# A change to a kernel

A Trainium2 kernel in Tile for eight cores. Each change is traced through the code before it is run; then its result is given, and at the end why.

## The inputs

From the reference program:

~~~python
kernel_name = 'mk_adj_ffn_d1_adj_r2_a2bb0b'
_drawn_inputs = setup_float32
def setup_float32(seed: int=0):
    np.random.seed(seed)
    _w = jnp.asarray
    def _rec_inputs():
        import jax
        import jax.numpy as jnp
        _gk = jax.random.key(0)
        x = -0.0002928 + 1 * jax.random.normal(jax.random.fold_in(_gk, 1), (2048, 256), jnp.float32)
        _w = (1.0 + jnp.arange(2048, dtype=jnp.float32)) ** (-0.5)
        _w = _w / _w.mean()
        _pij = jnp.clip(0.00195312 * _w[:, None] * _w[None, :], 0.0, 1.0)
        _a = jax.random.uniform(jax.random.fold_in(_gk, 2), (2048, 2048)) < _pij
        _a = jnp.logical_or(_a, jnp.eye(2048, dtype=bool))
        _af = _a.astype(jnp.float32)
        _af = _af * jax.random.uniform(jax.random.fold_in(_gk, 3), (2048, 2048), jnp.float32, 0.05, 1)
        adj = _af
        return (x, adj)
    x, adj = _rec_inputs()
    def _L0_gnn_setup():
        import jax, jax.numpy as jnp
        import numpy as np
        N = 4096
        DIN = 256
        DOUT = 256
        key = jax.random.key(0)
        k1, k2, k3 = jax.random.split(key, 3)
        x = jax.random.normal(k1, (N, DIN), dtype=jnp.float32)
        adj = jax.random.uniform(k2, (N, N), dtype=jnp.float32)
        W = jax.random.normal(k3, (DIN, DOUT), dtype=jnp.float32) * (1.0 / np.sqrt(DIN))
        b = jnp.zeros((DOUT,), dtype=jnp.float32)
        return {'x': x, 'adj': adj, 'W': W, 'b': b}
    _L0_gnn_all = _L0_gnn_setup()
    _L0_gnn_in = {k: v for k, v in _L0_gnn_all.items() if k in ('W', 'b')}
    del _L0_gnn_all
    def _L0_ffn_setup():
        import jax, jax.numpy as jnp
        import numpy as np
        TOP_K = 2
        key = jax.random.key(0)
        ks = jax.random.split(key, 4)
        B, S, D, H, E = (2, 2048, 256, 1024, 8)
        scale_in = 1.0 / np.sqrt(D)
        scale_h = 1.0 / np.sqrt(H)
        return {'x': jax.random.normal(ks[0], (B, S, D), dtype=jnp.float32), 'gate_w': jax.random.normal(ks[1], (D, E), dtype=jnp.float32) * scale_in, 'gate_b': jnp.zeros((E,), dtype=jnp.float32), 'w1': jax.random.normal(ks[2], (E, D, H), dtype=jnp.float32) * scale_in, 'b1': jnp.zeros((E, H), dtype=jnp.float32), 'w2': jax.random.normal(ks[3], (E, H, D), dtype=jnp.float32) * scale_h, 'b2': jnp.zeros((E, D), dtype=jnp.float32)}
    _L0_ffn_all = _L0_ffn_setup()
    _L0_ffn_in = {k: v for k, v in _L0_ffn_all.items() if k in ('gate_w', 'gate_b', 'w1', 'b1', 'w2', 'b2')}
    del _L0_ffn_all
    return {'x': x, 'adj': adj, 'L0_gnn_W': _L0_gnn_in['W'], 'L0_gnn_b': _L0_gnn_in['b'], 'L0_ffn_gate_w': _L0_ffn_in['gate_w'], 'L0_ffn_gate_b': _L0_ffn_in['gate_b'], 'L0_ffn_w1': _L0_ffn_in['w1'], 'L0_ffn_b1': _L0_ffn_in['b1'], 'L0_ffn_w2': _L0_ffn_in['w2'], 'L0_ffn_b2': _L0_ffn_in['b2']}
def setup_float32(seed=0):
    import zlib
    import numpy as np
    out = dict(_drawn_inputs(seed))
    spreads = {'L0_gnn_b': (0.0, 0.1),
     'L0_ffn_gate_b': (0.0, 0.1),
     'L0_ffn_b1': (0.0, 0.296),
     'L0_ffn_b2': (0.0, 0.1)}
    factors = {}
    for name, (base, spread) in spreads.items():
        noise = np.random.default_rng([zlib.crc32(name.encode()), seed]).standard_normal(out[name].shape)
        drawn = base * np.exp(spread * noise) if base else spread * noise
        out[name] = jnp.asarray(drawn.astype(out[name].dtype))
    for name, factor in factors.items():
        out[name] = (out[name] * factor).astype(out[name].dtype)
    return out
def setup_inputs():
    return {k: jnp.asarray(v).astype(jnp.bfloat16) for k, v in setup_float32(0).items()}
~~~

## The kernel

This version passes the check below.

~~~python
import contextlib
import types
import concourse.bass as bass
import concourse.tile as tile
from concourse import mybir
from concourse.libnrt import PhysicalAddress, get_dma_mask_from_physical, logical_to_physical_core_id
F32 = mybir.dt.float32
BF = mybir.dt.bfloat16
ALU = mybir.AluOpType
ACTF = mybir.ActivationFunctionType
ENG = mybir.EngineType
P = 128
EPS = 1e-5
C = 104
BIG = 512.0
def input_shard_spec():
    return {"adj": (("core_a", "core_b", "hbm"), None)}
def kernel(tc, ins, outs):
    nc = tc.nc
    x, adj = ins["x"], ins["adj"]
    W, bg = ins["L0_gnn_W"], ins["L0_gnn_b"]
    gw, gb = ins["L0_ffn_gate_w"], ins["L0_ffn_gate_b"]
    w1, b1, w2, b2 = ins["L0_ffn_w1"], ins["L0_ffn_b1"], ins["L0_ffn_w2"], ins["L0_ffn_b2"]
    out = outs[0]
    groups = [list(range(8))]
    pid = nc.scalar.partition_id()
    def after(dma, inst):
        tc.add_manual_dep(dma.ins, inst.ins.name,
                          mybir.DependencyInfo(mybir.DependencyClass.Sync, mybir.DependencyReason.DATA),
                          reason="bulk load behind the exchange")
    def later(inst, first):
        tc.add_manual_dep(inst.ins, first.ins.name,
                          mybir.DependencyInfo(mybir.DependencyClass.NoSync, mybir.DependencyReason.DATA),
                          reason="issue order")
    with tc.sbuf_pool(name="const", bufs=1) as cp, tc.sbuf_pool(name="work", bufs=1) as wp, \
         tc.sbuf_pool(name="rot", bufs=2) as rp, tc.psum_pool(name="ps", bufs=1) as pp:
        def big(shape, dt, name):
            return pp.tile(shape, dt, name=name, tag="w", bufs=3)
        def small(shape, dt, name):
            return pp.tile(shape, dt, name=name, tag="s", bufs=1)
        with tc.manual_schedule(engines={ENG.PE, ENG.DVE, ENG.Activation}):
            cuts = [0, 768, 1280, 1792, 2048]
            adj_sb = [cp.tile([P, 2, cuts[k + 1] - cuts[k]], BF, name=f"adj_sb{k}") for k in range(4)]
            adj_v = adj[:, :].rearrange("(p c) j -> p c j", c=2)
            x_own = cp.tile([P, 2, 256], BF, name="x_own")
            xcuts = [0, 4, 6, 8]
            x_sb = [cp.tile([P, xcuts[k + 1] - xcuts[k], 2, 256], BF, name=f"x_sb{k}") for k in range(3)]
            W_sb = cp.tile([P, 2, 256], BF, name="W_sb")
            for k in range(4):
                nc.sync.dma_start(out=adj_sb[k][:], in_=adj_v[:, :, cuts[k]:cuts[k + 1]])
            nc.scalar.dma_start(out=x_own[:], in_=x[bass.ds(pid * 256, 256), :].rearrange("(p c) d -> p c d", c=2))
            x_v = x[:, :].rearrange("(r p c) d -> p r c d", r=8, c=2)
            w1_sb = cp.tile([P, 8, 2, 1024], BF, name="w1_sb")
            w2_sb = cp.tile([P, 8, 8, 256], BF, name="w2_sb")
            for k in range(3):
                if k == 2:
                    nc.sync.dma_start(out=W_sb[:], in_=W[:, :].rearrange("(c p) n -> p c n", p=P))
                x_load = nc.sync.dma_start(out=x_sb[k][:], in_=x_v[:, xcuts[k]:xcuts[k + 1]])
            idb = cp.tile([P, P], BF, name="idb")
            idf = cp.tile([P, P], F32, name="idf")
            tri = cp.tile([P, P], BF, name="tri")
            iota = cp.tile([P, C], F32, name="iota")
            ones_b = cp.tile([P, 256], BF, name="ones_b")
            eps_t = cp.tile([P, 1], F32, name="eps_t")
            junk = wp.tile([P, 4], F32, name="junk")
            own = cp.tile([P, 2, 256], BF, name="own")
            near = cp.tile([P, 2, 256], BF, name="near")
            far = [cp.tile([P, 6, 256], BF, name=f"far{c}") for c in range(2)]
            nc.vector.memset(ones_b[:], 1.0)
            nc.vector.memset(eps_t[:], EPS)
            bg_sb = cp.tile([P, 256], BF, name="bg_sb")
            b1_sb = cp.tile([P, P], BF, name="b1_sb")
            b2_sb = cp.tile([P, 256], BF, name="b2_sb")
            gate = cp.tile([P, 2, P], BF, name="gate")
            nc.vector.memset(bg_sb[:], 0.0)
            nc.vector.memset(b1_sb[:], 0.0)
            nc.vector.memset(b2_sb[:], 0.0)
            nc.vector.memset(gate[:], 0.0)
            nc.vector.memset(near[:], 0.0)
            for c in range(2):
                nc.vector.memset(far[c][:], 0.0)
            nc.scalar.activation(out=junk[:, 0:1], in_=eps_t[:], func=ACTF.Sqrt)
            nc.gpsimd.memset(idb[:], 0.0)
            nc.gpsimd.affine_select(out=idb[:], in_=idb[:], compare_op=ALU.not_equal, fill=1.0, base=0,
                                    pattern=[[-1, P]], channel_multiplier=1)
            nc.gpsimd.memset(idf[:], 0.0)
            nc.gpsimd.affine_select(out=idf[:], in_=idf[:], compare_op=ALU.not_equal, fill=1.0, base=0,
                                    pattern=[[-1, P]], channel_multiplier=1)
            nc.gpsimd.dma_start(out=bg_sb[0:1], in_=bg[:].unsqueeze(0))
            gw_sb = cp.tile([P, 2, 8], BF, name="gw_sb")
            nc.gpsimd.dma_start(out=gw_sb[:], in_=gw[:, :].rearrange("(c p) n -> p c n", p=P))
            gb_sb = cp.tile([P, 8], BF, name="gb_sb")
            nc.gpsimd.dma_start(out=gb_sb[:], in_=gb[:].partition_broadcast(P))
            nc.gpsimd.dma_start(out=b1_sb[0:64], in_=b1[:, :].rearrange("e (c p) -> (e c) p", p=P))
            nc.gpsimd.dma_start(out=b2_sb[0:8], in_=b2[:, :])
            mv = wp.tile([P, 2, 2], F32, name="mv")
            st = wp.tile([P, 2, 6], F32, name="st")
            rn = wp.tile([P, 3, 2], F32, name="rn")
            part = wp.tile([P, 2, 4], F32, name="part")
            sd = wp.tile([P, 2], F32, name="sd")
            junk3 = [[wp.tile([P, cuts[q + 1] - cuts[q]], BF, name=f"junk3_{c}{q}") for q in range(4)] for c in range(2)]
            rs = wp.tile([P, 2], F32, name="rs")
            junk2 = wp.tile([P, 768], BF, name="junk2")
            adjT = cp.tile([P, 16, 256], BF, name="adjT")
            warm = pp.tile([P, 512], F32, name="warm", tag="a0")
            nc.vector.memset(rn[:, 2], 1.0)
            def heat(n, into=None):
                for _ in range(n):
                    nc.tensor.matmul((into or warm)[:, 0:256], lhsT=ones_b[:, 0:P], rhs=ones_b[:], start=True, stop=True)
            tps = {}
            def flip(k0, n):
                for k in range(k0, k0 + n):
                    if k % 4 == 0:
                        tps[k // 4] = big([P, 4, 256], BF, "tp") if k < 12 else pp.tile([P, 4, 256], BF, name="tp", tag="y", bufs=2)
                    r, cj = k // 2, k % 2
                    q = max(i for i in range(4) if cuts[i] <= r * 256)
                    lo = r * 256 - cuts[q]
                    for ci in range(2):
                        nc.tensor.transpose(tps[k // 4][:, k % 4, ci * P:(ci + 1) * P], adj_sb[q][:, ci, lo + cj:lo + 256:2], idb[:])
            def rowsum(out, q, c):
                n = cuts[q + 1] - cuts[q]
                nc.vector.tensor_scalar(out=junk3[c][q][:], in0=adj_sb[q][:, c], scalar1=1.0, scalar2=0.0, op0=ALU.mult, op1=ALU.add,
                                        accum_out=out)
            def rowpart(q):
                n = cuts[q + 1] - cuts[q]
                rowsum(part[:, 0, q:q + 1], q, 0)
                nc.scalar.activation(out=junk2[:, 0:n], in_=adj_sb[q][:, 1], func=ACTF.Copy, accum_out=part[:, 1, q:q + 1])
            heat(13)
            flip(0, 6)
            rowpart(0)
            flip(6, 4)
            rowpart(1)
            for c in range(2):
                nc.vector.bn_stats(out=st[:, c], in_=x_own[:, c])
            for c in range(2):
                nc.vector.bn_aggr(out=mv[:, c], in_=st[:, c])
            flip(10, 4)
            rowpart(2)
            nc.scalar.activation(out=sd[:], in_=mv[:, :, 1], func=ACTF.Sqrt, bias=eps_t[:])
            flip(14, 2)
            for c in range(2):
                rowsum(part[:, c, 3:4], 3, c)
            nc.vector.tensor_reduce(out=rs[:], in_=part[:], axis=mybir.AxisListType.X, op=ALU.add)
            nc.vector.reciprocal(rn[:, 0], sd[:])
            posm = wp.tile([P, 2], F32, name="posm")
            pre = wp.tile([P, 2], F32, name="pre")
            sq = wp.tile([P, 2], F32, name="sq")
            dinv = wp.tile([P, 2], F32, name="dinv")
            rnm = wp.tile([P, 3, 2], F32, name="rnm")
            scal = wp.tile([P, 3, 2], F32, name="scal")
            nc.vector.tensor_scalar(out=pre[:], in0=rs[:], scalar1=1.2e-38, scalar2=None, op0=ALU.max)
            nc.vector.scalar_tensor_tensor(out=rn[:, 1], in0=mv[:, :, 0], scalar=-1.0, in1=rn[:, 0], op0=ALU.mult, op1=ALU.mult)
            nc.scalar.copy(adjT[:, 0:2], tps[0][:, 0:2])
            nc.scalar.activation(out=sq[:], in_=pre[:], func=ACTF.Sqrt)
            nc.scalar.copy(adjT[:, 2:4], tps[0][:, 2:4])
            nc.scalar.copy(adjT[:, 4:6], tps[1][:, 0:2])
            nc.vector.tensor_scalar(out=posm[:], in0=rs[:], scalar1=0.0, scalar2=None, op0=ALU.is_gt)
            nc.vector.tensor_tensor(out=rnm[:], in0=rn[:], in1=posm[:].unsqueeze(1).broadcast_to([P, 3, 2]), op=ALU.mult)
            nc.vector.reciprocal(dinv[:], sq[:])
            ready = nc.vector.tensor_tensor(out=scal[:], in0=rnm[:], in1=dinv[:].unsqueeze(1).broadcast_to([P, 3, 2]), op=ALU.mult)
            after(x_load, ready)
            for kind, e in [(k, e) for e in range(6) for k in "12"] + [("1", 6), ("1", 7), ("2", 6), ("2", 7)]:
                if kind == "1":
                    w_load = nc.sync.dma_start(out=w1_sb[:, e], in_=w1[e].rearrange("(c p) h -> p c h", p=P))
                else:
                    w_load = nc.sync.dma_start(out=w2_sb[:, e], in_=w2[e].rearrange("(c p) d -> p c d", p=P))
                later(w_load, x_load)
            ab = wp.tile([P, 8, 2, 2], F32, name="ab")
            with tc.collective(replica_groups=groups, shared_outs=[ab[:]], sems=1) as cc:
                cc.remote_dma_broadcast_einops(ab[:].rearrange("p r k c -> p r (k c)"), scal[:, 0:2].rearrange("p k c -> p (k c)"),
                                               remote_sem=cc.sems[0], repeat="R p f -> S p R f")
                cc.wait_inc(cc.sems[0], 16, acquire=[ab[:]])
            nc.gpsimd.memset(tri[:], 1.0)
            nc.gpsimd.affine_select(out=tri[:], in_=tri[:], compare_op=ALU.is_gt, fill=0.0, base=0,
                                    pattern=[[1, P]], channel_multiplier=-1)
            nc.gpsimd.affine_select(out=tri[:], in_=tri[:], compare_op=ALU.not_equal, fill=-BIG, base=0,
                                    pattern=[[-1, P]], channel_multiplier=1)
            nc.gpsimd.iota(iota[:], pattern=[[1, C]], base=-int(BIG), channel_multiplier=0,
                                 allow_small_or_imprecise_dtypes=True)
            heat(9)
            sT_ps = small([6, P], F32, "sT_ps")
            nc.tensor.transpose(sT_ps[:], scal[:].rearrange("p k c -> p (k c)"), idf[:])
            u_ps = [pp.tile([P, 256], F32, name="u_ps", tag="y", bufs=2) for _ in range(2)]
            def seed(ci):
                nc.tensor.matmul(u_ps[ci][:], lhsT=idb[:], rhs=x_own[:, ci], start=True, stop=False)
                nc.tensor.matmul(u_ps[ci][:], lhsT=ones_b[:, 0:P], rhs=bg_sb[:], start=False, stop=False)
            seed(0)
            heat(1)
            mine = wp.tile([6, P], F32, name="mine")
            nc.scalar.copy(mine[:], sT_ps[:])
            nc.scalar.copy(adjT[:, 6:8], tps[1][:, 2:4])
            dB = cp.tile([P, 2, P], F32, name="dB")
            dB_ps = small([P, 2, P], F32, "dB_ps")
            for ci in range(2):
                nc.tensor.matmul(dB_ps[:, ci], lhsT=idf[0:6, 4 + ci:5 + ci].broadcast_to([6, P]), rhs=mine[:], start=True, stop=True)
            nc.vector.tensor_copy(adjT[:, 8:12], tps[2][:])
            nc.vector.tensor_copy(adjT[:, 12:14], tps[3][:, 0:2])
            xs = cp.tile([P, 16, 256], BF, name="xs")
            sup = [[pp.tile([P, P], F32, name=f"supA{dc}", tag=f"a{dc}") for dc in range(2)],
                   [big([P, P], F32, f"supB{dc}") for dc in range(2)]]
            second = iter(range(16))
            def prop(ci, k, dcs=(0, 1)):
                for dc in dcs:
                    nc.tensor.matmul(sup[ci][dc][:], lhsT=xs[:, k, dc * P:(dc + 1) * P], rhs=adjT[:, k, ci * P:(ci + 1) * P],
                                     start=(k == 0), stop=(k == 15))
            for k in range(16):
                r, c = k // 2, k % 2
                q = max(i for i in range(3) if xcuts[i] <= r)
                a_, b_ = ab[:, r, 0, c:c + 1], ab[:, r, 1, c:c + 1]
                if k % 3 == 2:
                    nc.scalar.activation(out=xs[:, k], in_=x_sb[q][:, r - xcuts[q], c], func=ACTF.Identity, scale=a_, bias=b_)
                else:
                    nc.vector.tensor_scalar(out=xs[:, k], in0=x_sb[q][:, r - xcuts[q], c], scalar1=a_, scalar2=b_,
                                                     op0=ALU.mult, op1=ALU.add)
                if k == 1:
                    nc.vector.tensor_copy(adjT[:, 14:16], tps[3][:, 2:4])
                if k == 2:
                    nc.scalar.copy(dB[:], dB_ps[:])
                prop(0, k)
                for _ in range({2: 2, 3: 1, 6: 1, 9: 1, 12: 1}.get(k, 0)):
                    prop(1, next(second))
            warm2 = big([P, 256], F32, "warm2")
            supT = wp.tile([P, 2, 2, P], BF, name="supT")
            x1b = wp.tile([P, 2, 256], BF, name="x1b")
            mv2 = wp.tile([P, 2, 2], F32, name="mv2")
            st2 = wp.tile([P, 2, 6], F32, name="st2")
            x1T = wp.tile([P, 2, 2, P], BF, name="x1T")
            gmean = wp.tile([P, 8], F32, name="gmean")
            gcf = wp.tile([P, 2, 8], F32, name="gcf")
            ghl = wp.tile([P, 2, 2, 8], BF, name="ghl")
            std = wp.tile([P, 2], F32, name="std")
            r2 = wp.tile([P, 2], F32, name="r2")
            nmr = wp.tile([P, 1], F32, name="nmr")
            hr2 = wp.tile([P, 2], F32, name="hr2")
            lg = wp.tile([P, 2, 8], F32, name="lg")
            m8 = wp.tile([P, 2, 8], F32, name="m8")
            selb = wp.tile([P, 2, 8], BF, name="selb")
            hb = wp.tile([P, 2, 256], BF, name="hb")
            nm = wp.tile([P, 2], F32, name="nm")
            th = wp.tile([P, 2, 8], F32, name="th")
            def scaled(ci):
                for dc in range(2):
                    nc.vector.tensor_tensor(out=supT[:, ci, dc], in0=sup[ci][dc][:], in1=dB[:, ci], op=ALU.mult)
            def update(ci):
                for dc in range(2):
                    nc.tensor.matmul(u_ps[ci][:], lhsT=supT[:, ci, dc], rhs=W_sb[:, dc], start=False, stop=(dc == 1))
                nc.vector.tensor_tensor(out=x1b[:, ci], in0=u_ps[ci][:], in1=x_own[:, ci], op=ALU.max)
            def flipped(ci, ps):
                for dc in range(2):
                    nc.tensor.transpose(ps[:, dc], x1b[:, ci, dc * P:(dc + 1) * P], idb[:])
                nc.scalar.copy(x1T[:, ci], ps[:])
            def stats(ci):
                nc.vector.bn_aggr(out=mv2[:, ci], in_=st2[:, ci])
                nc.scalar.activation(out=std[:, ci:ci + 1], in_=mv2[:, ci, 1:2], func=ACTF.Sqrt, bias=eps_t[:])
            def logits(ci, ps):
                for n, (hl, dc) in enumerate([(0, 0), (0, 1), (1, 0), (1, 1)]):
                    nc.tensor.matmul(ps[:], lhsT=x1T[:, ci, dc], rhs=ghl[:, hl, dc], start=(n == 0), stop=(n == 3))
            def best(ci, ps):
                nc.vector.scalar_tensor_tensor(out=lg[:, ci], in0=gb_sb[:], scalar=std[:, ci:ci + 1], in1=ps[:],
                                               op0=ALU.mult, op1=ALU.add)
                nc.vector.max(out=m8[:, ci], in_=lg[:, ci])
            gsum_ps = small([P, 8], F32, "gsum_ps")
            for dc in range(2):
                nc.tensor.matmul(gsum_ps[:], lhsT=ones_b[:, 0:P], rhs=gw_sb[:, dc], start=(dc == 0), stop=(dc == 1))
            nc.scalar.mul(gmean[:], gsum_ps[:], -1.0 / 256)
            nc.gpsimd.tensor_tensor(out=gcf[:], in0=gw_sb[:], in1=gmean[:].unsqueeze(1).broadcast_to([P, 2, 8]), op=ALU.add)
            nc.gpsimd.tensor_copy(ghl[:, 0], gcf[:])
            nc.gpsimd.tensor_tensor(out=ghl[:, 1], in0=gcf[:], in1=ghl[:, 0], op=ALU.subtract)
            scaled(0)
            for _ in range(4):
                prop(1, next(second))
            update(0)
            rest = list(second)
            for dc in range(2):
                for k in rest:
                    prop(1, k, (dc,))
            scaled(1)
            nc.vector.bn_stats(out=st2[:, 0], in_=x1b[:, 0])
            seed(1)
            flipped(0, small([P, 2, P], BF, "x1T0_ps"))
            b1T_ps = pp.tile([P, P], BF, name="b1T_ps", tag="y", bufs=2)
            nc.tensor.transpose(b1T_ps[:], b1_sb[:], idb[:])
            update(1)
            stats(0)
            nc.vector.bn_stats(out=st2[:, 1], in_=x1b[:, 1])
            lg0_ps = small([P, 8], F32, "lg0_ps")
            logits(0, lg0_ps)
            b1T = cp.tile([P, 64], F32, name="b1T")
            acc = [pp.tile([P, 256], F32, name=f"acc{ci}", tag=f"a{ci}") for ci in range(2)]
            nc.tensor.matmul(acc[0][:], lhsT=idb[:], rhs=x1b[:, 0], start=True, stop=False)
            heat(2, into=warm2)
            flipped(1, big([P, 2, P], BF, "x1T1_ps"))
            stats(1)
            best(0, lg0_ps)
            nc.vector.reciprocal(r2[:, 0:1], std[:, 0:1])
            nc.tensor.matmul(acc[1][:], lhsT=idb[:], rhs=x1b[:, 1], start=True, stop=False)
            heat(2, into=warm2)
            lg1_ps = big([P, 8], F32, "lg1_ps")
            logits(1, lg1_ps)
            heat(7, into=warm2)
            nc.vector.scalar_tensor_tensor(out=nmr[:], in0=mv2[:, 0, 0:1], scalar=-1.0, in1=r2[:, 0:1], op0=ALU.mult, op1=ALU.mult)
            nc.scalar.activation(out=hb[:, 0], in_=x1b[:, 0], func=ACTF.Identity, scale=r2[:, 0:1], bias=nmr[:])
            best(1, lg1_ps)
            nc.vector.tensor_tensor(out=selb[:], in0=lg[:], in1=m8[:, :, 1:2].broadcast_to([P, 2, 8]), op=ALU.is_ge)
            nc.vector.reciprocal(r2[:, 1:2], std[:, 1:2])
            rk_ps = small([P, 3, 8], F32, "rk_ps")
            nc.tensor.matmul(rk_ps[:, 0], lhsT=tri[:], rhs=selb[:, 0], start=True, stop=True)
            nc.tensor.matmul(rk_ps[:, 1], lhsT=ones_b[:, 0:P], rhs=selb[:, 0], start=True, stop=False)
            nc.tensor.matmul(rk_ps[:, 1], lhsT=tri[:], rhs=selb[:, 1], start=False, stop=True)
            for ci in range(2):
                nc.tensor.matmul(rk_ps[:, 2], lhsT=ones_b[:, 0:P], rhs=selb[:, ci], start=(ci == 0), stop=(ci == 1))
            nc.vector.tensor_scalar(out=hb[:, 1], in0=x1b[:, 1], scalar1=mv2[:, 1, 0:1], scalar2=r2[:, 1:2],
                                    op0=ALU.subtract, op1=ALU.mult)
            nc.scalar.activation(out=junk[:, 1:2], in_=eps_t[:], func=ACTF.Gelu)
            heat(2, into=warm2)
            nc.scalar.copy(b1T[:], b1T_ps[:, 0:64])
            nc.gpsimd.tensor_scalar(out=hr2[:], in0=r2[:], scalar1=0.5, scalar2=None, op0=ALU.mult)
            gT = wp.tile([P, 2, P], BF, name="gT")
            def experts(tag, slots, gater):
                return types.SimpleNamespace(tag=tag, slots=slots, gater=gater, iota=iota, Pm={}, Pg={}, xd={}, g1s={}, ygs={},
                                             PT=cp.tile([slots, 8, 2, P], BF, name=f"{tag}PT"))
            m = experts("", C, nc.gpsimd)
            def onehot(e0, e1):
                n = e1 - e0
                pm = cp.tile([P, 2, n, m.slots], BF, name=f"{m.tag}Pm{e0}")
                for e in range(e0, e1):
                    m.Pm[e] = (pm, e - e0)
                nc.vector.tensor_tensor(out=pm[:], in0=rk_sb[:, 0:2, e0:e1].unsqueeze(3).broadcast_to([P, 2, n, m.slots]),
                                        in1=m.iota[:].unsqueeze(1).unsqueeze(1).broadcast_to([P, 2, n, m.slots]), op=ALU.is_equal)
            def dispatch(e0, e1, dve):
                n = e1 - e0
                xd_ps = big([P, 2, n, m.slots], F32, "xd_ps") if e0 > 1 and e1 != 4 else pp.tile([P, 2, n, m.slots], F32, name="xd_ps", tag="y", bufs=2)
                for dc in range(2):
                    for ci in range(2):
                        nc.tensor.matmul(xd_ps[:, dc], lhsT=hb[:, ci, dc * P:(dc + 1) * P], rhs=m.Pm[e0][0][:, ci],
                                         start=(ci == 0), stop=(ci == 1))
                xg = cp.tile([P, 2, n, m.slots], BF, name=f"{m.tag}xd{e0}")
                for e in range(e0, e1):
                    m.xd[e] = (xg, e - e0)
                if dve:
                    nc.vector.tensor_copy(xg[:], xd_ps[:])
                else:
                    nc.scalar.copy(xg[:], xd_ps[:])
            def half1(e, hp):
                if hp == 0:
                    m.g1s[e] = rp.tile([P, 8, m.slots], BF, name=m.tag + "g1", bufs=4)
                h_ps = big([P, 4, m.slots], F32, "h_ps")
                for hh in range(4):
                    hc = 4 * hp + hh
                    for dc in range(2):
                        nc.tensor.matmul(h_ps[:, hh], lhsT=w1_sb[:, e, dc, hc * P:(hc + 1) * P],
                                         rhs=m.xd[e][0][:, dc, m.xd[e][1]], start=(dc == 0), stop=(dc == 1))
                hpre = rp.tile([P, 4, m.slots], F32, name=m.tag + "hpre", bufs=3)
                nc.vector.tensor_tensor(out=hpre[:], in0=h_ps[:],
                                        in1=b1T[:, e * 8 + 4 * hp:e * 8 + 4 * hp + 4].unsqueeze(2).broadcast_to([P, 4, m.slots]),
                                        op=ALU.add)
                nc.scalar.activation(out=m.g1s[e][:, 4 * hp:4 * hp + 4], in_=hpre[:], func=ACTF.Gelu)
            def layer1(e):
                half1(e, 0)
                half1(e, 1)
            def rows(e):
                y_ps = pp.tile([m.slots, 256], F32, name="y_ps", tag="y", bufs=2)
                for hc in range(8):
                    nc.tensor.matmul(y_ps[:], lhsT=m.g1s[e][:, hc], rhs=w2_sb[:, e, hc], start=(hc == 0), stop=(hc == 7))
                return y_ps
            def evac(e, y_ps, dve=True):
                yg = m.ygs[e] = rp.tile([m.slots, 256], BF, name=m.tag + "yg", bufs=3)
                if dve:
                    nc.vector.tensor_copy(yg[:], y_ps[:])
                else:
                    nc.scalar.copy(yg[:], y_ps[:])
            def gated(e0, e1):
                pg = cp.tile([P, 2, e1 - e0, m.slots], BF, name=f"{m.tag}Pg{e0}")
                for e in range(e0, e1):
                    m.Pg[e] = (pg, e - e0)
                m.gater.tensor_tensor(out=pg[:], in0=m.Pm[e0][0][:], in1=gate[:, :, e0:e1].unsqueeze(3).broadcast_to([P, 2, e1 - e0, m.slots]),
                                       op=ALU.mult)
            def combine(e):
                for ci in range(2):
                    nc.tensor.matmul(acc[ci][:], lhsT=m.PT[:, e, ci], rhs=m.ygs[e][:], start=False, stop=False)
            def slots(e0):
                PT_ps = big([m.slots, 4, 2, P], BF, "PT_ps")
                for e in range(4):
                    for ci in range(2):
                        nc.tensor.transpose(PT_ps[:, e, ci], m.Pg[e0 + e][0][:, ci, m.Pg[e0 + e][1]], idb[:])
                nc.vector.tensor_copy(m.PT[:, e0:e0 + 4], PT_ps[:])
            rk_sb = rk_ps
            den = wp.tile([P, 2, 8], F32, name="den")
            rec = wp.tile([P, 2, 8], F32, name="rec")
            top = wp.tile([P, 1], F32, name="top")
            topi = wp.tile([P, 1], mybir.dt.int32, name="topi")
            ex = wp.tile([P, 2, 8], F32, name="ex")
            sm = wp.tile([P, 2], F32, name="sm")
            rsm = wp.tile([P, 2], F32, name="rsm")
            onehot(0, 1)
            onehot(1, 2)
            onehot(2, 3)
            dispatch(0, 1, True)
            nc.vector.scalar_tensor_tensor(out=nm[:], in0=m8[:, :, 0], scalar=-0.5, in1=r2[:], op0=ALU.mult, op1=ALU.mult)
            dispatch(1, 2, False)
            for ci in range(2):
                nc.scalar.activation(out=th[:, ci], in_=lg[:, ci], func=ACTF.Tanh, bias=nm[:, ci:ci + 1],
                                     scale=hr2[:, ci:ci + 1])
            onehot(3, 4)
            dispatch(2, 3, True)
            half1(0, 0)
            nc.vector.tensor_reduce(out=top[:], in_=rk_ps[:, 2], axis=mybir.AxisListType.X, op=ALU.max)
            half1(0, 1)
            nc.vector.tensor_copy(topi[:], top[:])
            nc.vector.tensor_scalar(out=den[:], in0=th[:], scalar1=-1.0, scalar2=1.0, op0=ALU.mult, op1=ALU.add)
            nc.vector.reciprocal(rec[:], den[:])
            nc.vector.scalar_tensor_tensor(out=ex[:], in0=th[:], scalar=1.0, in1=rec[:], op0=ALU.add, op1=ALU.mult)
            dispatch(3, 4, False)
            half1(1, 0)
            nc.vector.tensor_reduce(out=sm[:], in_=ex[:], axis=mybir.AxisListType.X, op=ALU.add)
            half1(1, 1)
            nc.vector.reciprocal(rsm[:], sm[:])
            onehot(4, 6)
            for ci in range(2):
                nc.vector.scalar_tensor_tensor(out=gate[:, ci, 0:8], in0=ex[:, ci], scalar=rsm[:, ci:ci + 1], in1=selb[:, ci],
                                               op0=ALU.mult, op1=ALU.mult)
            gated(0, 1)
            gated(1, 2)
            gated(2, 3)
            gated(3, 4)
            gated(4, 6)
            y0 = rows(0)
            half1(2, 0)
            half1(2, 1)
            evac(0, y0, dve=False)
            y1 = rows(1)
            layer1(3)
            onehot(6, 8)
            gated(6, 8)
            dispatch(4, 6, False)
            evac(1, y1, dve=False)
            slots(0)
            y2 = rows(2)
            dispatch(6, 8, False)
            combine(0)
            evac(2, y2, dve=False)
            combine(1)
            gT_ps = big([P, 2, P], BF, "gT_ps")
            for ci in range(2):
                nc.tensor.transpose(gT_ps[:, ci], gate[:, ci], idb[:])
            nc.vector.tensor_copy(gT[:], gT_ps[:])
            slots(4)
            for e in range(4, 8):
                if e < 7:
                    layer1(e)
                if e == 6:
                    half1(7, 0)
                evac(e - 1, rows(e - 1))
                if e == 6:
                    half1(7, 1)
                combine(e - 2)
                if e == 6:
                    most = nc.values_load(topi[0:1, 0:1], engines=(ENG.PE, ENG.DVE, ENG.Activation),
                                          skip_runtime_bounds_check_because="compared only")
            def finish():
                yl = rp.tile([C, 2, P], BF, name="yl", bufs=1)
                yl_ps = [pp.tile([C, P], F32, name="yl_ps", tag="y", bufs=2) for _ in range(2)]
                for dh in range(2):
                    for hc in range(8):
                        nc.tensor.matmul(yl_ps[dh][:], lhsT=m.g1s[7][:, hc], rhs=w2_sb[:, 7, hc, dh * P:(dh + 1) * P], start=(hc == 0), stop=(hc == 7))
                    if dh == 0:
                        nc.vector.tensor_copy(yl[:, 0], yl_ps[0][:])
                    else:
                        nc.scalar.copy(yl[:, 1], yl_ps[1][:])
                combine(6)
                for ci in range(2):
                    nc.tensor.matmul(acc[ci][:], lhsT=gT[:, ci], rhs=b2_sb[:], start=False, stop=False)
                for ci in range(2):
                    for dh in range(2):
                        nc.tensor.matmul(acc[ci][:, dh * P:(dh + 1) * P], lhsT=m.PT[:, 7, ci], rhs=yl[:, dh], start=False, stop=(dh == 1))
                nc.scalar.copy(own[:, 0], acc[0][:])
                nc.vector.tensor_copy(own[:, 1], acc[1][:])
            with tc.If(most <= C, preferred_fallthrough_block=True) as fits:
                finish()
            with fits.Else():
                first_pass, lo, width = m, C, 32
                while lo < 256:
                    with (tc.If(most > lo) if lo > C else contextlib.nullcontext()):
                        m = experts(f"o{width}", width, nc.vector)
                        m.iota = cp.tile([P, width], F32, name=f"iota{width}")
                        nc.vector.tensor_scalar(out=m.iota[:], in0=iota[:, 0:width],
                                                scalar1=float(lo), scalar2=None, op0=ALU.add)
                        for e in range(0, 8, 2):
                            onehot(e, e + 2)
                            gated(e, e + 2)
                            dispatch(e, e + 2, e % 4 == 0)
                        slots(0)
                        slots(4)
                        for e in range(8):
                            layer1(e)
                            evac(e, rows(e))
                            if e > 0:
                                combine(e - 1)
                        combine(7)
                    lo += width
                    width = min(C, 256 - lo)
                m = first_pass
                finish()
            pieces = [(0, 2), (2, 4), (4, 6)]
            with tc.collective(replica_groups=groups, shared_outs=[near[:], far[0][:], far[1][:]], sems=7) as cc:
                for arm in tc.SwitchCoreId([ENG.Pool]):
                    me = arm.pa.phys
                    rank = arm.logical % 8
                    base = arm.logical - rank
                    phys = [logical_to_physical_core_id(base + r, arm.node_id_4) for r in range(8)]
                    assert phys[rank] == me
                    masks = [get_dma_mask_from_physical(p, phys[0]) for p in phys]
                    engines = [bin(m).count("1") for m in masks]
                    dst = PhysicalAddress.from_phys(phys[0], node_id=arm.pa.node_id)
                    to = dict(pid=dst.pnc, routing_id=dst.rid, dma_engine_mask=masks[rank])
                    if rank == 1:
                        cc.remote_dma(near[:], own[:], remote_sem=cc.sems[6], **to)
                    elif rank > 1:
                        n = (rank - 2) // 2
                        for c in range(2):
                            cc.remote_dma(far[c][:, rank - 2], own[:, c], remote_sem=cc.sems[3 * c + n], **to)
                    else:
                        cc.wait_entry_barrier(synchronizes=[])
                        cc.wait_inc(cc.sems[6], engines[1], acquire=[near[:]])
                        for c in range(2):
                            for n, (lo, hi) in enumerate(pieces):
                                cc.wait_inc(cc.sems[3 * c + n], sum(engines[lo + 2:hi + 2]), acquire=[far[c][:, lo:hi]])
            out_v = out[:, :].rearrange("(r p c) d -> p r c d", r=8, c=2)
            nc.sync.dma_start(out=out_v[:, 0], in_=own[:])
            nc.scalar.dma_start(out=out_v[:, 1], in_=near[:])
            for c in range(2):
                for n, (lo, hi) in enumerate(pieces):
                    eng = nc.sync if (3 * c + n) % 2 == 0 else nc.scalar
                    eng.dma_start(out=out_v[:, lo + 2:hi + 2, c], in_=far[c][:, lo:hi])
~~~

## The check

Each version is built for the chip and then run in the instruction-level simulator with its race detector on. The run must end, and the outputs must be finite and agree with the reference within bounds. A version can fail by a data race, a semaphore race, a deadlock, NaN or inf, wrong values, a read of memory that it has not written, or a refusal by the build. The simulator fills memory that was never written with NaN and refuses most reads of bytes that still belong to an earlier tile. Tile gives a tile its slot at its first write; tiles of one tag take their slots in the order in which the code first writes them, while other ready work may be reordered; a deadlock over slots is found when the kernel is built.

## Change 1, to the kernel above

~~~diff
--- before.py
+++ after.py
@@ -180,24 +180,24 @@
             heat(9)
             sT_ps = small([6, P], F32, "sT_ps")
             nc.tensor.transpose(sT_ps[:], scal[:].rearrange("p k c -> p (k c)"), idf[:])
-            u_ps = [pp.tile([P, 256], F32, name="u_ps", tag="y", bufs=2) for _ in range(2)]
+            sup = [[None] * 2, [big([P, P], F32, f"supB{dc}") for dc in range(2)]]
+            u_ps = [pp.tile([P, 256], F32, name="u_ps0", tag="y", bufs=2), big([P, 256], F32, "u_ps1")]
             def seed(ci):
                 nc.tensor.matmul(u_ps[ci][:], lhsT=idb[:], rhs=x_own[:, ci], start=True, stop=False)
                 nc.tensor.matmul(u_ps[ci][:], lhsT=ones_b[:, 0:P], rhs=bg_sb[:], start=False, stop=False)
             seed(0)
-            heat(1)
             mine = wp.tile([6, P], F32, name="mine")
             nc.scalar.copy(mine[:], sT_ps[:])
             nc.scalar.copy(adjT[:, 6:8], tps[1][:, 2:4])
             dB = cp.tile([P, 2, P], F32, name="dB")
+            seed(1)
             dB_ps = small([P, 2, P], F32, "dB_ps")
             for ci in range(2):
                 nc.tensor.matmul(dB_ps[:, ci], lhsT=idf[0:6, 4 + ci:5 + ci].broadcast_to([6, P]), rhs=mine[:], start=True, stop=True)
             nc.vector.tensor_copy(adjT[:, 8:12], tps[2][:])
             nc.vector.tensor_copy(adjT[:, 12:14], tps[3][:, 0:2])
             xs = cp.tile([P, 16, 256], BF, name="xs")
-            sup = [[pp.tile([P, P], F32, name=f"supA{dc}", tag=f"a{dc}") for dc in range(2)],
-                   [big([P, P], F32, f"supB{dc}") for dc in range(2)]]
+            sup[0] = [pp.tile([P, P], F32, name=f"supA{dc}", tag=f"a{dc}") for dc in range(2)]
             second = iter(range(16))
             def prop(ci, k, dcs=(0, 1)):
                 for dc in dcs:
@@ -219,7 +219,7 @@
                 prop(0, k)
                 for _ in range({2: 2, 3: 1, 6: 1, 9: 1, 12: 1}.get(k, 0)):
                     prop(1, next(second))
-            warm2 = big([P, 256], F32, "warm2")
+            warm2 = pp.tile([P, 256], F32, name="warm2", tag="y", bufs=2)
             supT = wp.tile([P, 2, 2, P], BF, name="supT")
             x1b = wp.tile([P, 2, 256], BF, name="x1b")
             mv2 = wp.tile([P, 2, 2], F32, name="mv2")
@@ -241,9 +241,10 @@
             def scaled(ci):
                 for dc in range(2):
                     nc.vector.tensor_tensor(out=supT[:, ci, dc], in0=sup[ci][dc][:], in1=dB[:, ci], op=ALU.mult)
-            def update(ci):
-                for dc in range(2):
+            def update(ci, dcs):
+                for dc in dcs:
                     nc.tensor.matmul(u_ps[ci][:], lhsT=supT[:, ci, dc], rhs=W_sb[:, dc], start=False, stop=(dc == 1))
+            def updated(ci):
                 nc.vector.tensor_tensor(out=x1b[:, ci], in0=u_ps[ci][:], in1=x_own[:, ci], op=ALU.max)
             def flipped(ci, ps):
                 for dc in range(2):
@@ -255,10 +256,6 @@
             def logits(ci, ps):
                 for n, (hl, dc) in enumerate([(0, 0), (0, 1), (1, 0), (1, 1)]):
                     nc.tensor.matmul(ps[:], lhsT=x1T[:, ci, dc], rhs=ghl[:, hl, dc], start=(n == 0), stop=(n == 3))
-            def best(ci, ps):
-                nc.vector.scalar_tensor_tensor(out=lg[:, ci], in0=gb_sb[:], scalar=std[:, ci:ci + 1], in1=ps[:],
-                                               op0=ALU.mult, op1=ALU.add)
-                nc.vector.max(out=m8[:, ci], in_=lg[:, ci])
             gsum_ps = small([P, 8], F32, "gsum_ps")
             for dc in range(2):
                 nc.tensor.matmul(gsum_ps[:], lhsT=ones_b[:, 0:P], rhs=gw_sb[:, dc], start=(dc == 0), stop=(dc == 1))
@@ -267,42 +264,44 @@
             nc.gpsimd.tensor_copy(ghl[:, 0], gcf[:])
             nc.gpsimd.tensor_tensor(out=ghl[:, 1], in0=gcf[:], in1=ghl[:, 0], op=ALU.subtract)
             scaled(0)
-            for _ in range(4):
-                prop(1, next(second))
-            update(0)
             rest = list(second)
             for dc in range(2):
                 for k in rest:
                     prop(1, k, (dc,))
+            update(0, (0, 1))
+            update(1, (0,))
             scaled(1)
-            nc.vector.bn_stats(out=st2[:, 0], in_=x1b[:, 0])
-            seed(1)
-            flipped(0, small([P, 2, P], BF, "x1T0_ps"))
+            updated(0)
+            update(1, (1,))
             b1T_ps = pp.tile([P, P], BF, name="b1T_ps", tag="y", bufs=2)
             nc.tensor.transpose(b1T_ps[:], b1_sb[:], idb[:])
-            update(1)
-            stats(0)
-            nc.vector.bn_stats(out=st2[:, 1], in_=x1b[:, 1])
-            lg0_ps = small([P, 8], F32, "lg0_ps")
-            logits(0, lg0_ps)
-            b1T = cp.tile([P, 64], F32, name="b1T")
+            heat(1, into=warm2)
+            updated(1)
+            flipped(0, small([P, 2, P], BF, "x1T0_ps"))
+            for ci in range(2):
+                nc.vector.bn_stats(out=st2[:, ci], in_=x1b[:, ci])
             acc = [pp.tile([P, 256], F32, name=f"acc{ci}", tag=f"a{ci}") for ci in range(2)]
             nc.tensor.matmul(acc[0][:], lhsT=idb[:], rhs=x1b[:, 0], start=True, stop=False)
-            heat(2, into=warm2)
             flipped(1, big([P, 2, P], BF, "x1T1_ps"))
-            stats(1)
-            best(0, lg0_ps)
-            nc.vector.reciprocal(r2[:, 0:1], std[:, 0:1])
+            lg_ps = [small([P, 8], F32, "lg0_ps"), big([P, 8], F32, "lg1_ps")]
+            logits(0, lg_ps[0])
             nc.tensor.matmul(acc[1][:], lhsT=idb[:], rhs=x1b[:, 1], start=True, stop=False)
             heat(2, into=warm2)
-            lg1_ps = big([P, 8], F32, "lg1_ps")
-            logits(1, lg1_ps)
+            stats(0)
+            stats(1)
+            logits(1, lg_ps[1])
             heat(7, into=warm2)
+            b1T = cp.tile([P, 64], F32, name="b1T")
+            nc.scalar.copy(b1T[:], b1T_ps[:, 0:64])
+            for ci in range(2):
+                nc.vector.scalar_tensor_tensor(out=lg[:, ci], in0=gb_sb[:], scalar=std[:, ci:ci + 1], in1=lg_ps[ci][:],
+                                               op0=ALU.mult, op1=ALU.add)
+            for ci in range(2):
+                nc.vector.max(out=m8[:, ci], in_=lg[:, ci])
+            nc.vector.reciprocal(r2[:], std[:])
+            nc.vector.tensor_tensor(out=selb[:], in0=lg[:], in1=m8[:, :, 1:2].broadcast_to([P, 2, 8]), op=ALU.is_ge)
             nc.vector.scalar_tensor_tensor(out=nmr[:], in0=mv2[:, 0, 0:1], scalar=-1.0, in1=r2[:, 0:1], op0=ALU.mult, op1=ALU.mult)
             nc.scalar.activation(out=hb[:, 0], in_=x1b[:, 0], func=ACTF.Identity, scale=r2[:, 0:1], bias=nmr[:])
-            best(1, lg1_ps)
-            nc.vector.tensor_tensor(out=selb[:], in0=lg[:], in1=m8[:, :, 1:2].broadcast_to([P, 2, 8]), op=ALU.is_ge)
-            nc.vector.reciprocal(r2[:, 1:2], std[:, 1:2])
             rk_ps = small([P, 3, 8], F32, "rk_ps")
             nc.tensor.matmul(rk_ps[:, 0], lhsT=tri[:], rhs=selb[:, 0], start=True, stop=True)
             nc.tensor.matmul(rk_ps[:, 1], lhsT=ones_b[:, 0:P], rhs=selb[:, 0], start=True, stop=False)
@@ -313,7 +312,6 @@
                                     op0=ALU.subtract, op1=ALU.mult)
             nc.scalar.activation(out=junk[:, 1:2], in_=eps_t[:], func=ACTF.Gelu)
             heat(2, into=warm2)
-            nc.scalar.copy(b1T[:], b1T_ps[:, 0:64])
             nc.gpsimd.tensor_scalar(out=hr2[:], in0=r2[:], scalar1=0.5, scalar2=None, op0=ALU.mult)
             gT = wp.tile([P, 2, P], BF, name="gT")
             def experts(tag, slots, gater):
~~~

### Trace

1. Hunks in order.
 (a) `sup` is created earlier as `[[None] * 2, [supB0, supB1]]`. `u_ps` becomes one tile of tag `y` and one of tag `w`, the `heat(1)` after `seed(0)` goes, `seed(1)` moves up before `dB_ps`, and `sup[0]` is filled in later.
 (b) `warm2` moves from tag `w` to tag `y`.
 (c) `update(ci)` is split into `update(ci, dcs)` (PE) and `updated(ci)` (DVE max into `x1b`).
 (d) `best` is removed.
 (e) The block after `scaled(0)` is reordered: the rest of `prop(1, ...)`, both updates, `scaled(1)`, `updated`, `b1T_ps`, flips, stats, logits. The two logit tiles keep tags `s` and `w`, and `b1T` is copied earlier.
 (f) The late `b1T` copy is removed.

2. Tag `w`, three slots. `tps[0..2]` hold them first. The next first write is `seed(1)` into `u_ps[1]`, although the `supB` tiles are created earlier; slots go by first write. Does `seed(1)` wait on something behind it? A `tps` slot is freed by copies into `adjT`. For `tps[0]` these are `nc.scalar.copy(adjT[:, 0:2], ...)` and `adjT[:, 2:4]`, both ahead in the Activation order and needing only PE transposes. That ends the question. `supB0` and `supB1` are first written in the trip k=2 by `prop(1, 0)`. They take the slots of `tps[1]` (last copy `adjT[:, 6:8]`) and `tps[2]` (`adjT[:, 8:12]` on DVE), all issued before the loop.

3. Tag `w` continued. After `u_ps1`, `supB0`, `supB1` come `x1T1_ps` and `lg1_ps`. `flipped(1)` follows `scaled(1)` and `updated(1)` in the code, the last readers of the three tiles, so slots free up without a cycle. `warm2` no longer holds one, so pressure falls.

4. Tag `y`, two slots: `tps[3]`, `u_ps[0]`, then `b1T_ps` (its transpose comes before the first `heat(1, into=warm2)`), then `warm2`, then the two `xd_ps` of experts 0 and 1. `b1T_ps` can take the slot of `tps[3]`, whose last read is `nc.vector.tensor_copy(adjT[:, 14:16], tps[3][:, 2:4])` at k=1. `warm2` takes that of `u_ps[0]`, last read by `updated(0)`, which stands earlier. `dispatch(0, 1)` and `dispatch(1, 2)` need the `b1T` copy and the last `heat(2, into=warm2)`; both precede them. No circle appears.

5. Tag `s`, one slot: `sT_ps`, `dB_ps`, `gsum_ps`, `x1T0_ps`, `lg0_ps`, `rk_ps`. `dB_ps` follows the read `nc.scalar.copy(mine[:], sT_ps[:])`; `x1T0_ps` follows `nc.scalar.mul(gmean...)`; `lg0_ps` follows the `x1T` copy; `rk_ps` follows the `lg` instruction on DVE. Tags `a0`, `a1`: `warm`, `supA`, `acc`, with `scaled(0)` reading `supA` before the first `acc` matmul. Orderly.

6. Accumulation bits. Does another `start=True` fall into the bank of an open group of `u_ps[1]`? PSUM tiles are padded to a bank, and `u_ps[1]` owns its bank from `seed(1)` to `updated(1)`. The Trainium skill's PSUM page says that a first matmul clears bits over its 2 KiB bank and the quadrants it writes, so groups in other banks leave it alone. `seed(1)` opens with `start=True`, and the updates use `start=False`; the group is sound as far as the flags go.

7. `sup[0]` is `[None, None]` until the assignment before the loop; `prop` and `scaled` run after it. The name closes.

8. The iterator `second`. Inside the loop 2+1+1+1+1 = 6 items go, 0 to 5. `rest` is then 6..15, ten items, and each `dc` runs them all: k=15 stops each group. All `xs[:, k]` and `adjT[:, k]` are written by the loop's end. Counts agree.

9. `supT` is `wp.tile([P, 2, 2, P], BF)`, bufs=1, with index `[:, ci, dc]`. Its only writer is `scaled(ci)`: `nc.vector.tensor_tensor(out=supT[:, ci, dc], ...)`. Its only reader is the matmul in `update`, `lhsT=supT[:, ci, dc]`. The calls in code order are:
 `scaled(0)` writes `supT[:, 0, 0]` and `supT[:, 0, 1]`;
 `update(0, (0, 1))` reads those two, both written;
 `update(1, (0,))` reads `supT[:, 1, 0]`;
 `scaled(1)` writes `supT[:, 1, 0]` and `supT[:, 1, 1]`;
 `updated(0)`;
 `update(1, (1,))` reads `supT[:, 1, 1]`, written.

10. Is there any earlier writer of `supT[:, 1, 0]`? No memset of `supT` exists among the opening memsets, and `scaled` is called nowhere else. So the third call reads 128 x 128 bf16 values that nothing has written. Could the scheduler put the matmul behind `scaled(1)`? Dependencies follow code order, so the read is the earlier access and the write of `scaled(1)` becomes a write-after-read that waits for it. PE is also in the manual schedule, keeping its order. The old code had `scaled(1)` before `update(1)`, so this read was covered; the new placement loses the cover.

11. Consequence: the fresh bytes are NaN in the simulator. The matmul would put NaN into `u_ps[1]`. The unwritten read comes before any such value.

12. Remaining places. `updated(1)` reads `u_ps[1]` after `update(1, (1,))`. `stats` for both chunks follow both `bn_stats`. `std` is complete before `nc.vector.reciprocal(r2[:], std[:])`; `nmr` and `hb` follow `r2`. `selb` follows both `max` instructions. `b1T` is written before `half1`. Each DVE instruction on `lg_ps[ci]` takes one PSUM tensor, which is legal. No second fault shows.

13. Weighing: slots, groups and the reordered tail hold. The one fault is the read of `supT[:, 1, 0]` by `update(1, (0,))` ahead of `scaled(1)`, certain on every schedule and on every core. NaN downstream is its effect. The forecast is a failure by a read of never-written memory, with NaN as the nearest alternative label.

Verdict before the run: it reads memory that it has not written, or goes out of bounds (chance of passing: 3 in 100).

### Result

The version read memory that it had not written, or went out of bounds.

~~~text
concourse.bass_interp.WorkerFailure: Worker process crashed during simulation: 1 (exit code 1), 2 (exit code 1), 3 (exit code 1), 4 (exit code 1), 5 (exit code 1), 6 (exit code 1), 7 (exit code 1), 8 (exit code 1)
Worker 1 raised RuntimeError: Attempt to read data for sbuf tensor supT_390 (id: 57) accessed memory that's uninitialized
(The other workers' errors are in this exception's `raised`, and on stderr.)
~~~

## Trying a fix

Step 10 found this fault. Worker 1's message names supT_390 (id: 57), the tile `supT`; the line at fault is `update(1, (0,))` placed above `scaled(1)`. A repair must put the write of `supT[:, 1, 0]` first; exchanging the two lines keeps the split updates.

~~~diff
--- before.py
+++ after.py
@@ -270,6 +270,6 @@
                     prop(1, k, (dc,))
             update(0, (0, 1))
+            scaled(1)
             update(1, (0,))
-            scaled(1)
             updated(0)
             update(1, (1,))
~~~

`scaled(1)` needs only the finished `sup[1]` groups and `dB`, so it waits on neither update. Both updates of chunk 1 then read written halves of `supT`, and `u_ps[1]` still adds dc 0 before dc 1. The slots of tags `w`, `y` and `s` keep their order of first writes, so no cycle arises. A fault hidden in the reordered tail remains the small risk. Chance of passing: 93 in 100.

The patched version passed the check.

The run confirms that `update(1, (0,))` may stand after `scaled(1)` and that no second fault was hidden behind it in the simulator; the patched version was not run on a chip. The patch cures the fault. PE keeps its order of matmuls, and the split updates stay, so it gives up only the premature read. Splitting `scaled(1)` by `dc`, with the half for `dc` 0 before that call, would be another place.

## Why change 1 failed

The rule comes from the order of writes and reads in the code: Tile orders accesses as the code gives them, so a read placed before the only write of its bytes gets no wait on that write, and the write becomes the access that waits. Before the change, `scaled(1)` stood ahead of the whole `update(1)`.

A chip would be harmed too (inferred, not run): it would accumulate whatever bytes lie there into `u_ps[1]`, and the later `scaled(1)` cannot mend a sum already taken.

The trace in hindsight. The forecast was right. Step 9 decided it by listing the calls on `supT` in code order, and step 10 closed the two escapes: no other writer or memset of `supT`, and no reordering that would place the matmul behind `scaled(1)`. The pass of the patched version, which keeps the moved `seed(1)`, `warm2` and logit tiles, settles in the simulator the doubts of steps 2 to 6 and 12. Step 11's NaN path stays not run, since the read was refused first. No step rested on left-out lines.

To carry over. When a change moves a consumer earlier, whole or split into partial calls, list for each index of the shared tile the call that writes it and the call that reads it, in code order; a read placed before the write that it needs gets no wait on that write, and takes never-written bytes or, where an earlier write exists, that write's older values.
